# Graph network with GCN aggregation and multi-head edge attention

A Trainium2 kernel in raw Bass, and a series of changes to it. Each change is traced through the code, then its result is given.

The kernel lays 103125 edges out in 832 steps of 128 edges (`lay_out_edges`), sorts them under a run-time flag, and then runs passes over 52 turns of 16 steps each. In `gcn_pass` and `score_pass` the gpsimd engine gathers node rows by `B.index_ring`. `gcn_pass` and `value_pass` add rows per destination block with one-hot matmuls into PSUM sums that `clear_sums` has started, and `segment_softmax` finds each destination's maximum with forward and backward scans along the edges and subtracts it before the exponential. Each engine has its own program inside an `nc.Block()`. Named semaphores order the engines, each with a running base that `advance` moves by the increments made, and `link` counts the vector engine's chained instructions on one of them.

## The inputs

The reference program's inputs, by name, type and shape:

~~~text
x: float32 [3125, 128]
src: int32 [103125]
dst: int32 [103125]
edge_weight: float32 [103125]
L0_gnn_Wq: float32 [128, 128]
L0_gnn_bq: float32 [128]
L0_gnn_Wk: float32 [128, 128]
L0_gnn_bk: float32 [128]
L0_gnn_Wv: float32 [128, 128]
L0_gnn_bv: float32 [128]
L0_gnn_Wo: float32 [128, 128]
L0_gnn_bo: float32 [128]
L0_gnn_ln1_g: float32 [128]
L0_gnn_ln1_b: float32 [128]
L0_gnn_W1: float32 [128, 512]
L0_gnn_b1: float32 [512]
L0_gnn_W2: float32 [512, 128]
L0_gnn_b2: float32 [128]
L0_gnn_ln2_g: float32 [128]
L0_gnn_ln2_b: float32 [128]
L1_gnn_W_self: float32 [2, 128, 128]
L1_gnn_b_self: float32 [2, 128]
L1_gnn_W_neigh: float32 [2, 128, 128]
L1_gnn_b_neigh: float32 [2, 128]
L1_gnn_layer_bias: float32 [2, 128]
L1_gnn_W_agg: float32 [128, 128]
L1_gnn_b_agg: float32 [128]
L2_gnn_W1l: float32 [128, 128]
L2_gnn_b1l: float32 [128]
L2_gnn_W1r: float32 [128, 128]
L2_gnn_b1r: float32 [128]
L2_gnn_a1: float32 [4, 32]
L2_gnn_c1: float32 [128]
L2_gnn_g1: float32 [128]
L2_gnn_be1: float32 [128]
L2_gnn_W2l: float32 [128, 128]
L2_gnn_b2l: float32 [128]
L2_gnn_W2r: float32 [128, 128]
L2_gnn_b2r: float32 [128]
L2_gnn_a2: float32 [4, 32]
L2_gnn_c2: float32 [128]
L2_gnn_g2: float32 [128]
L2_gnn_be2: float32 [128]
L2_gnn_W3l: float32 [128, 128]
L2_gnn_b3l: float32 [128]
L2_gnn_W3r: float32 [128, 128]
L2_gnn_b3r: float32 [128]
L2_gnn_a3: float32 [1, 128]
L2_gnn_c3: float32 [128]
L2_gnn_g3: float32 [128]
L2_gnn_be3: float32 [128]
L3_gnn_W: float32 [128, 128]
L3_gnn_b: float32 [128]
L3_gnn_gamma: float32 [128]
L3_gnn_beta: float32 [128]
~~~

## The kernel

This version passes the check below. Parts that the changes do not touch are left out, as marked.

~~~python
from contextlib import ExitStack
import concourse.bass as bass
import concourse.mybir as mybir
F32 = mybir.dt.float32
I32 = mybir.dt.int32
ALU = mybir.AluOpType
ACT = mybir.ActivationFunctionType
X_AXIS = mybir.AxisListType.X
P = 128
N_NODES = 3125
N_EDGES = 103125
D = 128
BLOCKS = -(-N_NODES // P)
GROUP = 4
WIDE = GROUP * D
GROUPS = -(-BLOCKS // GROUP)
BLOCKS_PAD = GROUPS * GROUP
NODES_PAD = BLOCKS_PAD * P
FULL_BLOCKS = N_NODES // P
LAST_NODES = N_NODES - FULL_BLOCKS * P
CHUNKS = -(-N_EDGES // P)
BODY = 16
TURNS = -(-(CHUNKS + BLOCKS - 1) // BODY)
STEPS = TURNS * BODY
STEP_GROUPS = STEPS // GROUP
BODY_GROUPS = BODY // GROUP
HALF = BODY // 2
STEP_COLS = -(-STEPS // P)
STEPS_PAD = STEP_COLS * P
EDGES_PER_ROW = CHUNKS + 2
TABLE_CHUNKS = EDGES_PER_ROW
FULL_ROWS = N_EDGES // EDGES_PER_ROW
LAST_EDGES = N_EDGES - FULL_ROWS * EDGES_PER_ROW
NO_NODE = 2 * 4096
EXTRA = 9
COLUMNS = 8 * 512
PARTS = 3
PART_COLS = PARTS * EXTRA
PART_WIDE = 128
EXTRA_SPLIT = 10
EXTRA_AT = BLOCKS * D
EXTRA_REST_AT = 7 * 512
assert EXTRA_AT + (EXTRA_SPLIT - 1) * PART_COLS + PART_WIDE <= EXTRA_REST_AT
assert EXTRA_REST_AT + (BLOCKS - EXTRA_SPLIT - 1) * PART_COLS + PART_WIDE <= COLUMNS
BIG = 1e30
SLOPE = 0.2
LN_EPS = 1e-5
# ... lines 48 to 50 left out
    def at(self, n):
        return n + self.base
    def advance(self, n):
        self.base += n
class Builder:
# ... lines 56 to 59 left out
    def sb(self, ctx, name, shape, dt=F32):
        self.names += 1
        return ctx.enter_context(self.nc.sbuf_tensor(f"{name}_{self.names}", shape, dt))
    def dram(self, name, shape, dt=F32):
        return self.nc.dram_tensor(f"scratch_{name}", shape, dt).ap()
# ... lines 65 to 67 left out
    def count(self, name):
        if name not in self.counts:
            self.counts[name] = Count(self.ctx.enter_context(self.nc.semaphore(f"s_{name}")))
        return self.counts[name]
# ... lines 72 to 84 left out
def over_groups(t):
    return t.rearrange("p (k d) -> p k d", d=D)
# ... lines 87 to 128 left out
def matmul_step(name, B, parts, after):
# ... lines 130 to 136 left out
    return (name, "tensor", after, mm)
def add_row_step(name, dst, src, row, op, after):
    def f(eng, g):
        r = row[:, :].rearrange("p (o d) -> p o d", o=1).to_broadcast([P, GROUP, D])
        return eng.tensor_tensor(over_groups(grp(dst, g)), over_groups(grp(src, g)), r, op)
    return (name, "vector", after, f)
def add_step(name, dst, a, b, after, op=ALU.add):
    return (name, "vector", after, lambda eng, g: eng.tensor_tensor(grp(dst, g), grp(a, g), grp(b, g), op))
def scale_heads_step(name, dst, src, factor, heads, after):
    n = GROUP * heads
    def f(eng, g):
# ... lines 148 to 150 left out
    return (name, "vector", after, f)
def leaky_step(name, dst, src, after):
    return (name, "vector", after, lambda eng, g: eng.scalar_tensor_tensor(
        out=grp(dst, g), in0=grp(src, g), scalar=SLOPE, in1=grp(src, g), op0=ALU.mult, op1=ALU.max))
def layernorm_steps(B, name, dst, src, after, gamma=None, beta=None):
    st, mv, rs = B.ln_stats, B.ln_mean_var, B.ln_rstd
    def stats(eng, g):
# ... lines 158 to 177 left out
    def centre(eng, g):
# ... lines 179 to 182 left out
        return ins
    def scale(eng, g):
        for k in range(GROUP):
            c, _, rstd = block_of(g, k)
# ... lines 187 to 199 left out
def load(B, pairs):
    landed = B.count("load")
    with B.nc.Block() as block:
        @block.sync
        def _(eng):
            for dst, src in pairs:
                eng.dma_start(dst, src, allow_slow_non_contiguous=True).then_inc(landed.sem, 16)
            eng.wait_ge(landed.sem, landed.at(16 * len(pairs)))
    landed.advance(16 * len(pairs))
def store(B, pairs):
    load(B, pairs)
def turn_weights(B, pairs):
    pe, act = B.count("turn_pe"), B.count("turn_act")
    with B.nc.Block() as block:
        @block.tensor
        def _(eng):
            for j, (_, src) in enumerate(pairs):
                eng.transpose(B.ps[:, j * 512:j * 512 + D], src, B.ident[:, :]).then_inc(pe.sem, 1)
        @block.scalar
        def _(eng):
            for j, (dst, _) in enumerate(pairs):
                eng.wait_ge(pe.sem, pe.at(j + 1))
                eng.activation(dst, B.ps[:, j * 512:j * 512 + D], ACT.Copy).then_inc(act.sem, 1)
    pe.advance(len(pairs))
    act.advance(len(pairs))
def backwards(row):
    return row[:, ::-1]
def sort_edges_if_needed(B, tab, dst_f, step_f, ones):
# ... lines 228 to 235 left out
    with ExitStack() as ctx:
# ... lines 237 to 250 left out
        with nc.Block() as block:
            @block.sync
            def _(eng):
                eng.wait_ge(ve.sem, ve.at(1))
                flat = tab["dst"].tensor
                eng.dma_start(follow[0:P - 1, :], bass.AP(tensor=flat, offset=1, ap=[[EDGES_PER_ROW, P - 1], [1, EDGES_PER_ROW]])
                              ).then_inc(dma.sem, 16)
                eng.dma_start(follow[P - 1:P, 0:EDGES_PER_ROW - 1],
                              bass.AP(tensor=flat, offset=1 + (P - 1) * EDGES_PER_ROW,
                                      ap=[[EDGES_PER_ROW, 1], [1, EDGES_PER_ROW - 1]])).then_inc(dma.sem, 16)
            @block.vector
            def _(eng):
                link = Chain(eng, ve)
                link(eng.memset(follow[:, :], NO_NODE))
                eng.memset(zero[:, :], 0.0)
                eng.wait_ge(dma.sem, dma.at(32))
                link(eng.tensor_tensor(falls[:, :], follow[:, :], dst_f[:, :], ALU.is_lt))
                link(eng.tensor_reduce(n_falls[:, :], falls[:, :], X_AXIS, ALU.add))
                eng.tensor_copy(edge_p[:, :], step_f[:, 0:1])
                eng.tensor_scalar(before[:, :], B.iota[:, :], step_f[:, 0:1], None, ALU.is_lt)
                eng.tensor_scalar(after[:, :], B.iota[:, :], step_f[:, 0:1], None, ALU.is_gt)
                eng.wait_ge(pe.sem, pe.at(1))
                link(eng.tensor_scalar(flag[:, :], B.ps[:, 0:1], 1.0, None, ALU.min))
            @block.tensor
            def _(eng):
                eng.wait_ge(ve.sem, ve.at(3))
                eng.matmul(B.ps[:, 0:1], ones[:, :], n_falls[:, :], start=True, stop=True).then_inc(pe.sem, 1)
        ve.advance(4)
# ... lines 279 to 282 left out
        def ts(dst, a, s1, s2, op1, op2=None):
            return ("vector", 1, lambda e, c: e.tensor_scalar(dst[:, :], a[:, :], s1, s2, op1, *([op2] if op2 else [])))
        def total_of(dst, src):
            return ("vector", 1, lambda e, c: e.tensor_reduce(dst[:, :], src[:, :], X_AXIS, ALU.add))
        def dma_step(make):
            return ("sync", 16, lambda e, c: e.dma_start(*make(c), allow_slow_non_contiguous=True))
        def scatter(table, index, src):
            return ("gpsimd", 1, lambda e, c: e.indirect_dma_start(
                table[:, :], bass.IndirectOffsetOnAxis(ap=index[:, 0:1], axis=0), src[:, :], None))
# ... lines 292 to 329 left out
        def program(which):
            def run(eng):
                unsorted = eng.value_load(flag[0:1, 0:1], min_val=0, max_val=1)
                with eng.If(unsorted):
# ... lines 334 to 336 left out
                    for moved, (steps, turns) in zip(moved_in, phases):
                        per = sum(n for _, n, _ in steps)
                        moves_per = sum(16 for e, _, _ in steps if e == "gpsimd")
                        def turn(c):
                            done, m = at, 0
                            for e, n, emit in steps:
# ... lines 343 to 366 left out
def lay_out_edges(B):
# ... lines 368 to 372 left out
    L = STEPS * P
# ... lines 374 to 376 left out
    with ExitStack() as ctx:
# ... lines 378 to 395 left out
        local = B.sb(ctx, "local", [P, STEP_COLS, P])
        key = B.sb(ctx, "key", [P, STEP_COLS, P])
        key_next = B.sb(ctx, "key_next", [P, STEP_COLS, P])
        halo = B.sb(ctx, "halo", [1, 2])
        reg_f = B.sb(ctx, "reg_f", [1, STEPS_PAD])
        far = B.sb(ctx, "far", [1, STEPS_PAD])
        ones = B.sb(ctx, "ones", [P, P])
        ve, po, pe, dma = (B.count(n) for n in ("edge_ve", "edge_po", "edge_pe", "edge_dma"))
        gat = B.count("edge_gather")
        dst_in = B.count("edge_dst")
        act = B.count("edge_act")
        kept = [B.count(f"kept{q}") for q in range(BODY_GROUPS)]
        with nc.Block() as block:
            @block.vector
            def _(eng):
                eng.memset(full["src"][:, :], 0)
                eng.memset(full["dst"][:, :], NO_NODE)
                eng.memset(full["w"][:, :], 0.0)
                eng.memset(ones[:, :], 1.0)
                eng.memset(B.x[:, :], 0.0)
                eng.memset(B.eps[:, :], LN_EPS)
                eng.memset(B.zeros[:, :], 0.0)
                eng.memset(halo[:, 0:1], BIG)
                eng.memset(halo[:, 1:2], -2.0 * NO_NODE * BIG)
                eng.memset(B.ident[:, :], 0.0).then_inc(ve.sem, 1)
            @block.gpsimd
            def _(eng):
                eng.iota(iota_i[:, :], [[1, P]], base=0, channel_multiplier=0)
                eng.iota(step_i[:, :], [[P, STEP_COLS]], base=0, channel_multiplier=1)
                eng.iota(block_i[:, :], [[1, BLOCKS - 1]], base=1, channel_multiplier=0)
                eng.wait_ge(ve.sem, ve.at(1))
                eng.affine_select(out=B.ident[:, :], in_=B.ident[:, :], compare_op=ALU.not_equal, fill=1.0,
                                  base=0, pattern=[[-1, P]], channel_multiplier=1)
        ve.advance(1)
        with nc.Block() as block:
            @block.sync
            def _(eng):
                n = 0
                for k in ("dst", "src", "w"):
                    t, v = full[k], flat[k]
                    here = dst_in if k == "dst" else dma
                    eng.dma_start(t[0:FULL_ROWS, :], v[0:FULL_ROWS * EDGES_PER_ROW].rearrange(
                        "(p j) -> p j", j=EDGES_PER_ROW)).then_inc(here.sem, 16)
                    eng.dma_start(t[FULL_ROWS:FULL_ROWS + 1, 0:LAST_EDGES],
                                  v[FULL_ROWS * EDGES_PER_ROW:N_EDGES].rearrange(
                                      "(p j) -> p j", p=1)).then_inc(here.sem, 16)
                    if here is dma:
                        n += 2
                eng.dma_start(over_groups(B.x[:, 0:FULL_BLOCKS * D]),
                              ins["x"][0:FULL_BLOCKS * P, :].rearrange("(b p) d -> p b d", p=P)
                              ).then_inc(dma.sem, 16)
                eng.dma_start(B.x[0:LAST_NODES, FULL_BLOCKS * D:(FULL_BLOCKS + 1) * D],
                              ins["x"][FULL_BLOCKS * P:N_NODES, :]).then_inc(dma.sem, 16)
                n += 2
                eng.wait_ge(dst_in.sem, dst_in.at(32))
                eng.wait_ge(dma.sem, dma.at(16 * n))
                for q, (k, t) in enumerate(full.items()):
                    whole = bass.AP(tensor=tab[k].tensor, offset=0, ap=[[EDGES_PER_ROW, P], [1, EDGES_PER_ROW]])
                    eng.dma_start(whole, t[:, :]).then_inc(kept[q].sem, 16)
                eng.dma_start(bass.AP(tensor=keys, offset=0, ap=[[1, 1], [1, 1]]), halo[:, 0:1]).then_inc(kept[3].sem, 16)
                eng.dma_start(bass.AP(tensor=keys, offset=L + 1, ap=[[1, 1], [1, 1]]), halo[:, 1:2]).then_inc(dma.sem, 16)
                n += 1
                eng.wait_ge(dma.sem, dma.at(16 * n))
                for c in kept:
                    eng.wait_ge(c.sem, c.at(16))
            @block.vector
            def _(eng):
                link = Chain(eng, ve)
                eng.wait_ge(dst_in.sem, dst_in.at(32))
                link(eng.tensor_copy(dst_f[:, :], full["dst"][:, :]))
                eng.tensor_copy(B.iota[:, :], iota_i[:, :])
                eng.tensor_copy(step_f[:, :], step_i[:, :])
                link(eng.tensor_copy(edge_of_block[:, :], block_i[:, :]))
                link(eng.tensor_scalar(first_step[:, :], edge_of_block[:, :], float(P), None, ALU.mult))
                with eng.Fori(0, BLOCKS - 1) as b:
                    eng.wait_ge(ve.sem, ve.at(3) + b)
                    eng.tensor_scalar(junk[:, :], dst_f[:, :], first_step[:, bass.ds(b, 1)], 0.0, ALU.is_lt,
                                      ALU.add, accum_out=below[:, bass.ds(b, 1)]).then_inc(ve.sem, 1)
                eng.wait_ge(pe.sem, pe.at(1))
                link.n += BLOCKS - 1
                link(eng.tensor_copy(start_i[:, :], B.ps[:, 0:BLOCKS - 1]))
                link(eng.tensor_scalar(start_i[:, :], start_i[:, :], 7, None, ALU.arith_shift_right))
                link(eng.tensor_copy(first_step[:, :], start_i[:, :]))
                link(eng.tensor_tensor(first_step[:, :], first_step[:, :], edge_of_block[:, :], ALU.add))
                link(eng.tensor_tensor(
                    entered[:, :, :],
                    first_step[:, :].rearrange("p (o b) -> p o b", o=1).to_broadcast([P, STEP_COLS, BLOCKS - 1]),
                    step_f[:, :].rearrange("p (s o) -> p s o", o=1).to_broadcast([P, STEP_COLS, BLOCKS - 1]),
                    ALU.is_le))
                link(eng.tensor_reduce(block_f[:, :], entered[:, :, :], X_AXIS, ALU.add))
                link(eng.tensor_tensor(chunk_f[:, :], step_f[:, :], block_f[:, :], ALU.subtract))
                link(eng.tensor_scalar(chunk_f[:, :], chunk_f[:, :], float(TABLE_CHUNKS - 1), None, ALU.min))
                link(eng.tensor_copy(chunk_i[:, :], chunk_f[:, :]))
                link(eng.tensor_scalar(base_f[:, :], block_f[:, :], float(P), None, ALU.mult))
            @block.tensor
            def _(eng):
                eng.wait_ge(ve.sem, ve.at(3 + BLOCKS - 1))
                eng.matmul(B.ps[:, 0:BLOCKS - 1], ones[:, :], below[:, :], start=True, stop=True).then_inc(pe.sem, 1)
        dst_in.advance(32)
        dma.advance(16 * (2 * 2 + 2 + 1))
        for c in kept:
            c.advance(16)
        ve.advance(3 + BLOCKS - 1 + 10)
        pe.advance(1)
        sort_edges_if_needed(B, tab, dst_f, step_f, ones)
        with nc.Block() as block:
            @block.gpsimd
            def _(eng):
                n = 0
                for k in tab:
                    for c in range(STEP_COLS):
                        eng.indirect_dma_start(rows[k][:, c, :], None, tab[k][:, :],
                                               bass.IndirectOffsetOnAxis(ap=chunk_i[:, c:c + 1], axis=0)
                                               ).then_inc(gat.sem, 16)
                        n += 1
                eng.dma_start(block_of_step.rearrange("(c p) -> p c", p=P), block_f[:, :],
                              allow_slow_non_contiguous=True).then_inc(gat.sem, 16)
                n += 1
                eng.wait_ge(gat.sem, gat.at(16 * n))
        gat.advance(16 * (3 * STEP_COLS + 1))
        with nc.Block() as block:
            @block.sync
            def _(eng):
                eng.dma_start(reg_f[:, :], block_of_step.rearrange("(o s) -> o s", o=1)).then_inc(dma.sem, 16)
                eng.wait_ge(ve.sem, ve.at(4))
                for c in range(STEP_COLS):
                    m = min(P, STEPS - c * P)
                    eng.dma_start(bass.AP(tensor=keys, offset=1 + c * P * P, ap=[[P, m], [1, P]]),
                                  key[0:m, c, :]).then_inc(dma.sem, 16)
                eng.wait_ge(dma.sem, dma.at(16 * (1 + STEP_COLS)))
                for c in range(STEP_COLS):
                    m = min(P, STEPS - c * P)
                    eng.dma_start(key_next[0:m, c, :],
                                  bass.AP(tensor=keys, offset=2 + c * P * P, ap=[[P, m], [1, P]])).then_inc(dma.sem, 16)
            @block.vector
            def _(eng):
                link = Chain(eng, ve)
                eng.tensor_copy(src_f[:, :, :], rows["src"][:, :, :])
                eng.memset(key_next[:, :, :], 0.0)
                base = base_f[:, :].rearrange("p (c o) -> p c o", o=1).to_broadcast([P, STEP_COLS, P])
                link(eng.tensor_tensor(local[:, :, :], rows["dst"][:, :, :], base, ALU.subtract))
                link(eng.tensor_scalar(local[:, :, :], local[:, :, :], -0.5, P - 0.5, ALU.max, ALU.min))
                link(eng.tensor_tensor(key[:, :, :], local[:, :, :], base, ALU.add))
                link(eng.tensor_scalar(key[:, :, :], key[:, :, :], -BIG, None, ALU.mult))
                eng.wait_ge(dma.sem, dma.at(16 * (1 + 2 * STEP_COLS)))
                link(eng.tensor_tensor(key_next[:, :, :], key[:, :, :], key_next[:, :, :], ALU.not_equal))
                columns = B.columns[:, :].rearrange("p (i c s) -> p i c s", c=2, s=BODY)
                of_block = reg_f[:, 0:STEPS].rearrange("p (i s) -> p i s", s=BODY)
                beyond = far[:, 0:STEPS].rearrange("p (i s) -> p i s", s=BODY)
                link(eng.tensor_scalar(columns[:, :, 0, :], of_block, float(D), None, ALU.mult))
                link(eng.tensor_scalar(beyond, of_block, float(EXTRA_SPLIT),
                                       float(EXTRA_REST_AT - EXTRA_AT - EXTRA_SPLIT * PART_COLS), ALU.is_ge, ALU.mult))
                link(eng.tensor_scalar(of_block, of_block, float(PART_COLS), float(EXTRA_AT), ALU.mult, ALU.add))
                link(eng.tensor_tensor(columns[:, :, 1, :], of_block, beyond, ALU.add))
            @block.tensor
            def _(eng):
                eng.wait_ge(ve.sem, ve.at(2))
                for j, t in enumerate((src_f, local, rows["w"])):
                    if j == 2:
                        eng.wait_ge(act.sem, act.at(1))
                    for c in range(STEP_COLS):
                        at = (j % 2) * 1024 + c * P
                        ins = eng.transpose(B.ps[:, at:at + P], t[:, c, :], B.ident[:, :])
                    ins.then_inc(pe.sem, 1)
                eng.wait_ge(act.sem, act.at(2))
                eng.wait_ge(ve.sem, ve.at(5))
                for c in range(STEP_COLS):
                    ins = eng.transpose(B.ps[:, 1024 + c * P:1024 + (c + 1) * P], key_next[:, c, :], B.ident[:, :])
                ins.then_inc(pe.sem, 1)
            @block.scalar
            def _(eng):
                for j, t in enumerate((B.edge_src, B.edge_local, B.edge_weight, B.edge_last)):
                    eng.wait_ge(pe.sem, pe.at(j + 1))
                    at = (j % 2) * 1024
                    eng.activation(t[:, :], B.ps[:, at:at + STEPS_PAD], ACT.Copy).then_inc(act.sem, 1)
        ve.advance(9)
        dma.advance(16 * (1 + 2 * STEP_COLS))
# ... lines 573 to 578 left out
class ColumnRegisters:
    def __init__(self, B, eng, with_extras=False):
        self.B, self.eng, self.tables = B, eng, 2 if with_extras else 1
        self.regs = [eng.alloc_register(f"column{B.fresh()}") for j in range(self.tables * BODY)]
    def load(self, turn):
        self.eng.load(self.regs, self.B.columns[0:1, bass.ds(turn * (2 * BODY), self.tables * BODY)])
        top = (BLOCKS - 1) * D, COLUMNS - PART_WIDE
        values = [self.eng.snap(r, donate=True, min_val=0, max_val=top[j // BODY]) for j, r in enumerate(self.regs)]
        return values[:BODY], values[BODY:]
    def free(self):
        for r in self.regs:
            self.eng.free_register(r)
def gather_rows(B, eng, slots, table, width, s, sems):
    eng.indirect_dma_start(slots[:, s * width:(s + 1) * width], None, table,
                           bass.IndirectOffsetOnAxis(ap=B.index_ring[:, s:s + 1], axis=0)
                           ).then_inc(sems[s].sem, 16)
def clear_sums(B, eng):
    for b in range(8):
        eng.matmul(B.bank(b), B.zeros[:, 0:P], B.zeros[:, :], start=True, stop=True, skip_group_check=True)
def gcn_pass(B, table):
    nc = B.nc
    with ExitStack() as ctx:
# ... lines 601 to 605 left out
        with nc.Block() as block:
            @block.scalar
            def _(eng):
                with eng.Fori(0, TURNS) as i:
                    for h in range(2):
                        eng.wait_ge(used.sem, used.at(h + 1) + i * 2)
                        eng.activation(B.index_ring[:, h * HALF:(h + 1) * HALF],
                                       B.edge_src[:, bass.ds(i * BODY + h * HALF, HALF)], ACT.Copy
                                       ).then_inc(index.sem, 1)
            @block.gpsimd
            def _(eng):
                with eng.Fori(0, TURNS) as i:
                    for h in range(2):
                        eng.wait_ge(index.sem, index.at(h + 1) + i * 2)
                        eng.sem_inc(wait_holder.sem, 1)
                        for s in range(h * HALF, (h + 1) * HALF):
                            gather_rows(B, eng, rows, table, D, s, landed)
            @block.vector
            def _(eng):
                with eng.Fori(0, TURNS) as i:
                    for h in range(2):
                        eng.wait_ge(used.sem, used.at(h + 1) + i * 2)
                        for s in range(h * HALF, (h + 1) * HALF):
                            t = i * BODY + s
                            ins = eng.tensor_scalar(hot[:, s, :], B.iota[:, :], B.edge_local[:, bass.ds(t, 1)],
                                                    B.edge_weight[:, bass.ds(t, 1)], ALU.is_equal, ALU.mult)
                        ins.then_inc(hot_made.sem, 1)
            @block.tensor
            def _(eng):
                eng.sem_inc(used.sem, 2)
                clear_sums(B, eng)
                columns = ColumnRegisters(B, eng)
                with eng.Fori(0, TURNS) as i:
                    sum_at, _ = columns.load(i)
                    for h in range(2):
                        eng.wait_ge(hot_made.sem, hot_made.at(h + 1) + i * 2)
                        for k in range(HALF):
                            s = h * HALF + k
                            eng.wait_ge(landed[s].sem, landed[s].at(16) + i * 16)
                            ins = eng.matmul(B.ps[:, bass.ds(sum_at[s], D)], hot[:, s, :],
                                             rows[:, s * D:(s + 1) * D], start=False, stop=True,
                                             skip_group_check=True)
                        ins.then_inc(used.sem, 1)
                columns.free()
# ... lines 650 to 654 left out
def score_pass(B, table, width, heads, queries, att, logits):
    nc = B.nc
    dim = D // heads
    with ExitStack() as ctx:
# ... lines 659 to 671 left out
        with nc.Block() as block:
            @block.gpsimd
            def _(eng):
                with eng.Fori(0, TURNS) as i:
                    for h in range(2):
                        eng.wait_ge(index.sem, index.at(h + 1) + i * 2)
                        for q in range(2 * h, 2 * h + 2):
                            eng.wait_ge(kept[q].sem, kept[q].at(0) + i * 16)
                            eng.sem_inc(wait_holder.sem, 1)
                            for s in range(q * GROUP, (q + 1) * GROUP):
                                gather_rows(B, eng, rows, table, width, s, landed)
            @block.sync
            def _(eng):
                with eng.Fori(0, TURNS) as i:
                    for q in range(BODY_GROUPS):
                        for s in range(q * GROUP, (q + 1) * GROUP):
                            eng.wait_ge(landed[s].sem, landed[s].at(16) + i * 16)
                        eng.dma_start(over_groups(B.spool[bass.ds((i * BODY_GROUPS + q) * P, P), :]),
                                      group_rows(q, width - D)).then_inc(kept[q].sem, 16)
                for q in range(BODY_GROUPS):
                    eng.wait_ge(kept[q].sem, kept[q].at(16 * TURNS))
            @block.scalar
            def _(eng):
                with eng.Fori(0, TURNS) as i:
                    for q in range(BODY_GROUPS):
                        if q % 2 == 0:
                            h = q // 2
                            eng.wait_ge(zed.sem, zed.at((2 * h + 2) * per) + i * (BODY_GROUPS * per))
                            eng.activation(B.index_ring[:, h * HALF:(h + 1) * HALF],
                                           B.edge_src[:, bass.ds(i * BODY + h * HALF, HALF)], ACT.Copy
                                           ).then_inc(index.sem, 1)
                        n = i * BODY_GROUPS + q
                        eng.wait_ge(turned.sem, turned.at(3) + n)
                        eng.wait_ge(asked.sem, asked.at(1) + n)
                        eng.activation(hot_t[:, q % 2, :], B.bank(q % 2), ACT.Copy).then_inc(hot_kept.sem, 1)
            @block.vector
            def _(eng):
# ... lines 709 to 713 left out
                with eng.Fori(0, TURNS) as i:
                    for q in range(BODY_GROUPS):
# ... lines 716 to 718 left out
                        for s in range(q * GROUP, (q + 1) * GROUP):
                            eng.wait_ge(landed[s].sem, landed[s].at(16) + i * 16)
                        zz = z[:, q % 2, :]
                        query = B.bank(2 + q % 2)
# ... lines 723 to 770 left out
def segment_softmax(B, heads, scale, logits, extra, with_max):
    nc = B.nc
    slices = min(P // heads, 64)
    R = heads * slices
    per_slice = STEPS // slices
    L = per_slice * P
    batch = per_slice // 13
    n_batch = per_slice // batch
    BW = batch * P
    keys = B.keys.tensor
    with ExitStack() as ctx:
        lt = B.sb(ctx, "lt", [R, L])
        fw = B.sb(ctx, "fw", [R, L])
        key = B.sb(ctx, "keyrow", [R, L + 2])
        reset = B.sb(ctx, "reset", [R, L + 1], mybir.dt.bfloat16)
        ends = B.sb(ctx, "ends", [R, 4])
        end_keys = B.sb(ctx, "end_keys", [R, 2])
        row = B.sb(ctx, "row", [1, 4 * R + 1])
        open_f = B.sb(ctx, "open_f", [1, R + 1])
        open_b = B.sb(ctx, "open_b", [1, R + 1])
        pen = B.sb(ctx, "pen", [1, 2 * R])
        carry_row = B.sb(ctx, "carry_row", [1, 2 * R])
        carry = B.sb(ctx, "carry", [R, 2])
        stage = B.sb(ctx, "stage", [P, 2, batch * R])
        pe, act, ve, dma, staged = (B.count(n) for n in ("seg_pe", "seg_act", "seg_ve", "seg_dma", "seg_staged"))
        lg = logits[:, 0:STEPS * heads].rearrange("p (s t h) -> p t h s", s=slices, h=heads)
        ex = extra[:, :].rearrange("p (s t c) -> p t c s", s=slices, c=EXTRA)
        chain_n = 15
        ops = 2 if with_max else 1
        with nc.Block() as block:
            @block.sync
            def _(eng):
                for h in range(heads):
                    eng.dma_start(key[h * slices:(h + 1) * slices, :],
                                  bass.AP(tensor=keys, offset=0, ap=[[L, slices], [1, L + 2]])).then_inc(dma.sem, 16)
            @block.tensor
            def _(eng):
                for j in range(n_batch):
                    if j >= 7:
                        eng.wait_ge(act.sem, act.at(j - 6))
                    eng.wait_ge(staged.sem, staged.at(j + 1))
                    for m in range(batch):
# ... lines 813 to 815 left out
                    ins.then_inc(pe.sem, 1)
                eng.wait_ge(ve.sem, ve.at(4))
                eng.wait_ge(act.sem, act.at(n_batch))
                for c in range(4):
                    ins = eng.transpose(B.ps[0:1, c * 128:c * 128 + R], ends[:, c:c + 1], B.ident[0:R, 0:R])
                ins.then_inc(pe.sem, 1)
                eng.wait_ge(ve.sem, ve.at(12))
                for c in range(2):
                    ins = eng.transpose(B.ps[0:R, 512 + c:512 + c + 1], carry_row[:, c * R:(c + 1) * R],
                                        B.ident[0:1, 0:1])
                ins.then_inc(pe.sem, 1)
                eng.wait_ge(ve.sem, ve.at(chain_n))
                for j in range(n_batch):
                    if j >= 7:
                        eng.wait_ge(ve.sem, ve.at(chain_n + (j - 6) * ops))
                    for m in range(batch):
                        at = (j % 7) * 512 + m * P
                        g = j * batch + m
                        ins = eng.transpose(B.ps[:, at:at + R], lt[:, g * P:(g + 1) * P], B.ident[0:R, 0:R])
                    ins.then_inc(pe.sem, 1)
            @block.scalar
            def _(eng):
                for j in range(n_batch):
                    eng.wait_ge(pe.sem, pe.at(j + 1))
                    eng.activation(lt[:, j * BW:(j + 1) * BW], B.ps[0:R, (j % 7) * 512:(j % 7) * 512 + BW],
                                   ACT.Copy).then_inc(act.sem, 1)
                eng.wait_ge(ve.sem, ve.at(4))
                eng.activation(fw[:, :], key[:, 1:L + 1], ACT.Identity, bias=end_keys[:, 0:1]).then_inc(act.sem, 1)
                eng.wait_ge(act.sem, act.at(n_batch + 1))
                eng.activation(key[:, 1:L + 1], key[:, 1:L + 1], ACT.Identity, bias=end_keys[:, 1:2], scale=-1.0
                               ).then_inc(act.sem, 1)
                for j in range(n_batch):
                    t = slice(j * batch, (j + 1) * batch)
                    eng.wait_ge(ve.sem, ve.at(chain_n + (j + 1) * ops))
                    eng.activation(ex[:, t, 0:heads, :], lg[:, t, :, :], ACT.Exp, scale=scale
                                   ).then_inc(act.sem, 1)
            @block.vector
            def _(eng):
                link = Chain(eng, ve)
                eng.memset(open_f[:, 0:1], -BIG)
# ... lines 856 to 859 left out
                for j in range(n_batch):
                    if j >= 2:
                        eng.wait_ge(pe.sem, pe.at(j - 1))
                    eng.tensor_copy(stage[:, j % 2, :].rearrange("p (t h s) -> p t h s", t=batch, h=heads),
                                    lg[:, j * batch:(j + 1) * batch, :, :]).then_inc(staged.sem, 1)
                eng.wait_ge(dma.sem, dma.at(16 * heads))
                link(eng.tensor_tensor(reset[:, :], key[:, 1:L + 2], key[:, 0:L + 1], ALU.subtract))
                eng.tensor_tensor(ends[:, 2:3], key[:, L:L + 1], key[:, 1:2], ALU.subtract)
                eng.tensor_copy(ends[:, 3:4], reset[:, 0:1])
                eng.tensor_scalar(end_keys[:, 0:1], key[:, 1:2], -1.0, None, ALU.mult)
                eng.tensor_copy(end_keys[:, 1:2], key[:, L:L + 1])
                eng.wait_ge(act.sem, act.at(n_batch))
                link(eng.tensor_tensor_scan(fw[:, :], reset[:, 0:L], lt[:, :], -BIG, ALU.add, ALU.max))
                link(eng.tensor_tensor_scan(backwards(lt[:, :]), backwards(reset[:, 1:L + 1]), backwards(fw[:, :]),
                                            -BIG, ALU.add, ALU.max))
                eng.tensor_copy(ends[:, 0:1], fw[:, L - 1:L])
                link(eng.tensor_copy(ends[:, 1:2], lt[:, 0:1]))
                eng.wait_ge(pe.sem, pe.at(n_batch + 1))
                link(eng.tensor_copy(row[:, 0:4 * R].rearrange("p (c r) -> p c r", c=4),
                                     B.ps[0:1, 0:512].rearrange("p (c r) -> p c r", c=4)[:, :, 0:R]))
# ... lines 880 to 882 left out
                link(eng.tensor_tensor(pen[:, R:2 * R], going_on_next, through, ALU.add))
                link(eng.tensor_tensor_scan(open_f[:, 1:R + 1], pen[:, 0:R], fwd_end, -BIG, ALU.add, ALU.max))
                link(eng.tensor_tensor_scan(backwards(open_b[:, 0:R]), backwards(pen[:, R:2 * R]),
                                            backwards(bwd_end), -BIG, ALU.add, ALU.max))
                link(eng.tensor_tensor(carry_row[:, 0:R], open_f[:, 0:R], going_on, ALU.add))
                link(eng.tensor_tensor(carry_row[:, R:2 * R], open_b[:, 1:R + 1], going_on_next, ALU.add))
                link(eng.tensor_scalar(carry_row[:, :], carry_row[:, :], -BIG, None, ALU.max))
                eng.wait_ge(pe.sem, pe.at(n_batch + 2))
                link(eng.tensor_copy(carry[:, :], B.ps[0:R, 512:514]))
                eng.wait_ge(act.sem, act.at(n_batch + 1))
                link(eng.scalar_tensor_tensor(out=lt[:, :], in0=fw[:, :], scalar=carry[:, 0:1], in1=lt[:, :],
                                              op0=ALU.add, op1=ALU.max))
                eng.wait_ge(act.sem, act.at(n_batch + 2))
                link(eng.scalar_tensor_tensor(out=lt[:, :], in0=key[:, 1:L + 1], scalar=carry[:, 1:2], in1=lt[:, :],
                                              op0=ALU.add, op1=ALU.max))
                assert link.n == chain_n
                last = B.edge_last[:, 0:STEPS].rearrange("p (s t o) -> p t o s", s=slices, o=1)
                for j in range(n_batch):
                    eng.wait_ge(pe.sem, pe.at(n_batch + 3 + j))
                    t = slice(j * batch, (j + 1) * batch)
                    top = B.ps[:, (j % 7) * 512:(j % 7) * 512 + 512].rearrange(
                        "p (t q) -> p t q", q=P)[:, 0:batch, 0:R].rearrange("p t (h s) -> p t h s", h=heads)
                    if with_max:
                        eng.tensor_tensor(ex[:, t, heads:2 * heads, :], top,
                                          last[:, t, :, :].to_broadcast([P, batch, heads, slices]),
                                          ALU.mult).then_inc(ve.sem, 1)
                    eng.tensor_tensor(lg[:, t, :, :], lg[:, t, :, :], top, ALU.subtract).then_inc(ve.sem, 1)
        pe.advance(2 * n_batch + 2)
        act.advance(2 * n_batch + 2)
        ve.advance(chain_n + n_batch * ops)
        dma.advance(16 * heads)
        staged.advance(n_batch)
def value_pass(B, heads, extra, extra_width):
    nc = B.nc
    dim = D // heads
    BF16 = mybir.dt.bfloat16
    with ExitStack() as ctx:
        vals = B.sb(ctx, "vals", [P, BODY_GROUPS, WIDE])
# ... lines 921 to 933 left out
        with nc.Block() as block:
            @block.sync
            def _(eng):
                with eng.Fori(0, TURNS) as i:
                    for q in range(BODY_GROUPS):
                        n = i * BODY_GROUPS + q
                        eng.wait_ge(mixed.sem, mixed.at(1) + n)
                        eng.dma_start(vals[:, q, :], B.spool[bass.ds(n * P, P), :]).then_inc(loaded[q].sem, 16)
            @block.scalar
            def _(eng):
                eng.wait_ge(blank.sem, blank.at(1))
                with eng.Fori(0, TURNS) as i:
                    for q in range(BODY_GROUPS):
                        n = i * BODY_GROUPS + q
                        eng.wait_ge(used.sem, used.at(1) + n)
                        eng.activation(part(q, 0), extras_of(n), ACT.Copy).then_inc(halved.sem, 1)
                        eng.wait_ge(hot_made.sem, hot_made.at(1) + n)
                        eng.activation(hot_b[:, q, :, :], hot[:, q, :, :], ACT.Copy).then_inc(halved.sem, 1)
                        eng.wait_ge(split.sem, split.at(1) + n * 2)
                        eng.activation(part(q, 1), rest[:, q, :, 0:extra_width], ACT.Copy).then_inc(halved.sem, 1)
            @block.gpsimd
            def _(eng):
                with eng.Fori(0, TURNS) as i:
                    for q in range(BODY_GROUPS):
                        n = i * BODY_GROUPS + q
                        eng.wait_ge(halved.sem, halved.at(1) + n * 3)
                        eng.tensor_tensor(rest[:, q, :, 0:extra_width], extras_of(n), part(q, 0), ALU.subtract
                                          ).then_inc(split.sem, 1)
                        eng.wait_ge(halved.sem, halved.at(3) + n * 3)
                        eng.tensor_tensor(part(q, 2), rest[:, q, :, 0:extra_width], part(q, 1), ALU.subtract
                                          ).then_inc(split.sem, 1)
            @block.vector
            def _(eng):
                eng.memset(B.extra_sums[:, :, :], 1.0)
                eng.memset(parts[:, :, :, :], 0.0).then_inc(blank.sem, 1)
                eng.sem_inc(mixed.sem, BODY_GROUPS)
                with eng.Fori(0, TURNS) as i:
                    for q in range(BODY_GROUPS):
                        n = i * BODY_GROUPS + q
                        eng.wait_ge(used.sem, used.at(1) + n)
                        one_hot(B, eng, hot[:, q, :, :], n * GROUP).then_inc(hot_made.sem, 1)
                        eng.wait_ge(loaded[q].sem, loaded[q].at(16) + i * 16)
                        f = extra[:, bass.ds(n * (GROUP * EXTRA), GROUP * EXTRA)].rearrange(
                            "p (k c) -> p k c", c=EXTRA)[:, :, 0:heads].rearrange(
                            "p k (h o) -> p k h o", o=1).to_broadcast([P, GROUP, heads, dim])
                        eng.tensor_tensor(mix[:, q, :].rearrange("p (k h d) -> p k h d", k=GROUP, h=heads),
                                          vals[:, q, :].rearrange("p (k h d) -> p k h d", k=GROUP, h=heads),
                                          f, ALU.mult).then_inc(mixed.sem, 1)
            @block.tensor
            def _(eng):
                eng.sem_inc(used.sem, BODY_GROUPS)
                clear_sums(B, eng)
                columns = ColumnRegisters(B, eng, with_extras=True)
                with eng.Fori(0, TURNS) as i:
                    sum_at, extra_at = columns.load(i)
                    for q in range(BODY_GROUPS):
                        n = i * BODY_GROUPS + q
                        eng.wait_ge(halved.sem, halved.at(2) + n * 3)
                        eng.wait_ge(split.sem, split.at(2) + n * 2)
                        eng.wait_ge(mixed.sem, mixed.at(BODY_GROUPS + 1) + n)
                        for k in range(GROUP):
                            s = q * GROUP + k
                            eng.matmul(B.ps[:, bass.ds(sum_at[s], D)], hot[:, q, k, :],
                                       mix[:, q, k * D:(k + 1) * D], start=False, stop=True,
                                       skip_group_check=True)
                            ins = eng.matmul(B.ps[:, bass.ds(extra_at[s], PART_WIDE)], hot_b[:, q, k, :], parts[:, q, k, :],
                                             start=False, stop=True, skip_group_check=True)
                        ins.then_inc(used.sem, 1)
                columns.free()
# ... lines 1003 to 1239 left out
def build(nc, ins, out):
    with ExitStack() as ctx:
        B = Builder(nc, ctx, ins, out)
        B.ps = ctx.enter_context(nc.psum_tensor("sums", [P, 8 * 512], F32))
# ... lines 1244 to 1265 left out
def kernel(**inputs):
# ... lines 1267 to 1271 left out
    for name, value in inputs.items():
        a = np.ascontiguousarray(value)
        arrays["in_" + name] = a
        handles[name] = nc.dram_tensor("in_" + name, a.shape, mybir.dt.from_np(a.dtype), kind="ExternalInput").ap()
    out = nc.dram_tensor("out", (N_NODES, D), F32, kind="ExternalOutput").ap()
# ... lines 1277 to 1280 left out
~~~

## The check

Each version is built for the chip and then run in the instruction-level simulator with its race detector on. The run must end, and the outputs must be finite and agree with the reference within bounds. A version can fail by a data race (a PSUM bank conflict among them), a semaphore race, a deadlock, NaN or inf, wrong values, a read of memory that it has not written, or a refusal by the build. The simulator fills memory that was never written with NaN and refuses most reads of bytes that still belong to an earlier tile.

## Change 1, to the kernel above

~~~diff
--- before.py
+++ after.py
@@ -784,7 +784,6 @@
         key = B.sb(ctx, "keyrow", [R, L + 2])
         reset = B.sb(ctx, "reset", [R, L + 1], mybir.dt.bfloat16)
         ends = B.sb(ctx, "ends", [R, 4])
-        end_keys = B.sb(ctx, "end_keys", [R, 2])
         row = B.sb(ctx, "row", [1, 4 * R + 1])
         open_f = B.sb(ctx, "open_f", [1, R + 1])
         open_b = B.sb(ctx, "open_b", [1, R + 1])
@@ -795,7 +794,7 @@
         pe, act, ve, dma, staged = (B.count(n) for n in ("seg_pe", "seg_act", "seg_ve", "seg_dma", "seg_staged"))
         lg = logits[:, 0:STEPS * heads].rearrange("p (s t h) -> p t h s", s=slices, h=heads)
         ex = extra[:, :].rearrange("p (s t c) -> p t c s", s=slices, c=EXTRA)
-        chain_n = 15
+        chain_n = 17
         ops = 2 if with_max else 1
         with nc.Block() as block:
             @block.sync
@@ -839,11 +838,6 @@
                     eng.wait_ge(pe.sem, pe.at(j + 1))
                     eng.activation(lt[:, j * BW:(j + 1) * BW], B.ps[0:R, (j % 7) * 512:(j % 7) * 512 + BW],
                                    ACT.Copy).then_inc(act.sem, 1)
-                eng.wait_ge(ve.sem, ve.at(4))
-                eng.activation(fw[:, :], key[:, 1:L + 1], ACT.Identity, bias=end_keys[:, 0:1]).then_inc(act.sem, 1)
-                eng.wait_ge(act.sem, act.at(n_batch + 1))
-                eng.activation(key[:, 1:L + 1], key[:, 1:L + 1], ACT.Identity, bias=end_keys[:, 1:2], scale=-1.0
-                               ).then_inc(act.sem, 1)
                 for j in range(n_batch):
                     t = slice(j * batch, (j + 1) * batch)
                     eng.wait_ge(ve.sem, ve.at(chain_n + (j + 1) * ops))
@@ -866,8 +860,6 @@
                 link(eng.tensor_tensor(reset[:, :], key[:, 1:L + 2], key[:, 0:L + 1], ALU.subtract))
                 eng.tensor_tensor(ends[:, 2:3], key[:, L:L + 1], key[:, 1:2], ALU.subtract)
                 eng.tensor_copy(ends[:, 3:4], reset[:, 0:1])
-                eng.tensor_scalar(end_keys[:, 0:1], key[:, 1:2], -1.0, None, ALU.mult)
-                eng.tensor_copy(end_keys[:, 1:2], key[:, L:L + 1])
                 eng.wait_ge(act.sem, act.at(n_batch))
                 link(eng.tensor_tensor_scan(fw[:, :], reset[:, 0:L], lt[:, :], -BIG, ALU.add, ALU.max))
                 link(eng.tensor_tensor_scan(backwards(lt[:, :]), backwards(reset[:, 1:L + 1]), backwards(fw[:, :]),
@@ -889,11 +881,11 @@
                 link(eng.tensor_scalar(carry_row[:, :], carry_row[:, :], -BIG, None, ALU.max))
                 eng.wait_ge(pe.sem, pe.at(n_batch + 2))
                 link(eng.tensor_copy(carry[:, :], B.ps[0:R, 512:514]))
-                eng.wait_ge(act.sem, act.at(n_batch + 1))
+                link(eng.tensor_scalar(fw[:, :], key[:, 1:L + 1], key[:, 1:2], None, ALU.subtract))
                 link(eng.scalar_tensor_tensor(out=lt[:, :], in0=fw[:, :], scalar=carry[:, 0:1], in1=lt[:, :],
                                               op0=ALU.add, op1=ALU.max))
-                eng.wait_ge(act.sem, act.at(n_batch + 2))
-                link(eng.scalar_tensor_tensor(out=lt[:, :], in0=key[:, 1:L + 1], scalar=carry[:, 1:2], in1=lt[:, :],
+                link(eng.tensor_scalar(fw[:, :], key[:, 1:L + 1], -1.0, key[:, L:L + 1], ALU.mult, ALU.add))
+                link(eng.scalar_tensor_tensor(out=lt[:, :], in0=fw[:, :], scalar=carry[:, 1:2], in1=lt[:, :],
                                               op0=ALU.add, op1=ALU.max))
                 assert link.n == chain_n
                 last = B.edge_last[:, 0:STEPS].rearrange("p (s t o) -> p t o s", s=slices, o=1)
@@ -908,7 +900,7 @@
                                           ALU.mult).then_inc(ve.sem, 1)
                     eng.tensor_tensor(lg[:, t, :, :], lg[:, t, :, :], top, ALU.subtract).then_inc(ve.sem, 1)
         pe.advance(2 * n_batch + 2)
-        act.advance(2 * n_batch + 2)
+        act.advance(2 * n_batch)
         ve.advance(chain_n + n_batch * ops)
         dma.advance(16 * heads)
         staged.advance(n_batch)
~~~

The change moves the two full-row computations on `key` from the scalar engine to the vector engine, writes both results into `fw`, and drops `end_keys`. Two things are to be checked: whether `fw` is overwritten only after its last reader has finished at each step, and whether `chain_n` and `act.advance(2 * n_batch)` match the increments made and the values that the other engines wait for.

`fw` is first written by the forward `tensor_tensor_scan`. Its readers are the backward scan and `eng.tensor_copy(ends[:, 0:1], fw[:, L - 1:L])`. The tensor engine transposes `ends` after `ve.at(4)`, and the vector engine waits for `pe.at(n_batch + 1)` and `pe.at(n_batch + 2)` before the new `tensor_scalar` writes `fw`, so both readers are done. The second `tensor_scalar` follows the `scalar_tensor_tensor` that read the first difference. All four stand in `link`, which already orders the backward scan behind the forward scan whose `fw` it reads. No printed line writes `key` after its load any more, so both differences come from the loaded keys.

Two linked instructions are added, so the 15 that `assert link.n == chain_n` counted become 17. They come after the copy into `carry`, increment 13, so `ve.at(4)` and `ve.at(12)` mark the same instructions, and `ve.at(chain_n)` marks the last write of `lt`. The scalar engine now makes `n_batch` copies and `n_batch` exponentials, which is `2 * n_batch`. No remaining wait on `act` asks for more than `act.at(n_batch)`.

Verdict: it passes the check.

Result: the version passed the check.

## Change 2, on top of change 1

~~~diff
--- before.py
+++ after.py
@@ -402,7 +402,6 @@
         ones = B.sb(ctx, "ones", [P, P])
         ve, po, pe, dma = (B.count(n) for n in ("edge_ve", "edge_po", "edge_pe", "edge_dma"))
         gat = B.count("edge_gather")
-        dst_in = B.count("edge_dst")
         act = B.count("edge_act")
         kept = [B.count(f"kept{q}") for q in range(BODY_GROUPS)]
         with nc.Block() as block:
@@ -431,23 +430,20 @@
             @block.sync
             def _(eng):
                 n = 0
-                for k in ("dst", "src", "w"):
-                    t, v = full[k], flat[k]
-                    here = dst_in if k == "dst" else dma
+                for k, t in full.items():
+                    v = flat[k]
                     eng.dma_start(t[0:FULL_ROWS, :], v[0:FULL_ROWS * EDGES_PER_ROW].rearrange(
-                        "(p j) -> p j", j=EDGES_PER_ROW)).then_inc(here.sem, 16)
+                        "(p j) -> p j", j=EDGES_PER_ROW)).then_inc(dma.sem, 16)
                     eng.dma_start(t[FULL_ROWS:FULL_ROWS + 1, 0:LAST_EDGES],
                                   v[FULL_ROWS * EDGES_PER_ROW:N_EDGES].rearrange(
-                                      "(p j) -> p j", p=1)).then_inc(here.sem, 16)
-                    if here is dma:
-                        n += 2
+                                      "(p j) -> p j", p=1)).then_inc(dma.sem, 16)
+                    n += 2
                 eng.dma_start(over_groups(B.x[:, 0:FULL_BLOCKS * D]),
                               ins["x"][0:FULL_BLOCKS * P, :].rearrange("(b p) d -> p b d", p=P)
                               ).then_inc(dma.sem, 16)
                 eng.dma_start(B.x[0:LAST_NODES, FULL_BLOCKS * D:(FULL_BLOCKS + 1) * D],
                               ins["x"][FULL_BLOCKS * P:N_NODES, :]).then_inc(dma.sem, 16)
                 n += 2
-                eng.wait_ge(dst_in.sem, dst_in.at(32))
                 eng.wait_ge(dma.sem, dma.at(16 * n))
                 for q, (k, t) in enumerate(full.items()):
                     whole = bass.AP(tensor=tab[k].tensor, offset=0, ap=[[EDGES_PER_ROW, P], [1, EDGES_PER_ROW]])
@@ -458,10 +454,13 @@
                 eng.wait_ge(dma.sem, dma.at(16 * n))
                 for c in kept:
                     eng.wait_ge(c.sem, c.at(16))
+        dma.advance(16 * (3 * 2 + 2 + 1))
+        for c in kept:
+            c.advance(16)
+        with nc.Block() as block:
             @block.vector
             def _(eng):
                 link = Chain(eng, ve)
-                eng.wait_ge(dst_in.sem, dst_in.at(32))
                 link(eng.tensor_copy(dst_f[:, :], full["dst"][:, :]))
                 eng.tensor_copy(B.iota[:, :], iota_i[:, :])
                 eng.tensor_copy(step_f[:, :], step_i[:, :])
@@ -491,10 +490,6 @@
             def _(eng):
                 eng.wait_ge(ve.sem, ve.at(3 + BLOCKS - 1))
                 eng.matmul(B.ps[:, 0:BLOCKS - 1], ones[:, :], below[:, :], start=True, stop=True).then_inc(pe.sem, 1)
-        dst_in.advance(32)
-        dma.advance(16 * (2 * 2 + 2 + 1))
-        for c in kept:
-            c.advance(16)
         ve.advance(3 + BLOCKS - 1 + 10)
         pe.advance(1)
         sort_edges_if_needed(B, tab, dst_f, step_f, ones)
~~~

The change removes `dst_in`, counts all edge loads on `dma`, and moves the vector and tensor work into a second `nc.Block()` after the loads and table stores. Two things are to be checked: whether `full["dst"]` has landed before `tensor_copy` reads it into `dst_f` without a semaphore wait, and whether `dma.advance(16 * (3 * 2 + 2 + 1))` equals the increments that the first block makes on `dma`.

Both loads of `full["dst"]` now increment `dma`. In the first block the sync engine waits for `dma.at(16 * n)` with n = 8, which is 128. That is the exact sum of six edge loads and two loads of `B.x`, so it is reached only when each of them has posted all 16. The table stores follow, then a wait for 144 and for every `kept`. The sync program leaves the block after that.

A block boundary orders the engines in this kernel. The gpsimd engine writes `iota_i` in one block, and `eng.tensor_copy(B.iota[:, :], iota_i[:, :])` reads it in a later one with no wait on the gpsimd engine between. The copy into `dst_f` stands in the second block, so it starts after the loads have landed.

The increments on `dma` in the first block are 3 * 2 edge loads, 2 loads of `B.x` and one store of `halo[:, 1:2]`: nine times 16, or 144, the amount advanced. The other halo store counts on `kept[3]` and the three table stores on `kept[0]` to `kept[2]`, so each takes 16. The first block does not touch `ve` or `pe`.

Verdict: it passes the check.

Result: the version passed the check.

## Change 3, on top of change 2

~~~diff
--- before.py
+++ after.py
@@ -779,6 +779,7 @@
         key = B.sb(ctx, "keyrow", [R, L + 2])
         reset = B.sb(ctx, "reset", [R, L + 1], mybir.dt.bfloat16)
         ends = B.sb(ctx, "ends", [R, 4])
+        end_keys = B.sb(ctx, "end_keys", [R, 2])
         row = B.sb(ctx, "row", [1, 4 * R + 1])
         open_f = B.sb(ctx, "open_f", [1, R + 1])
         open_b = B.sb(ctx, "open_b", [1, R + 1])
@@ -789,7 +790,7 @@
         pe, act, ve, dma, staged = (B.count(n) for n in ("seg_pe", "seg_act", "seg_ve", "seg_dma", "seg_staged"))
         lg = logits[:, 0:STEPS * heads].rearrange("p (s t h) -> p t h s", s=slices, h=heads)
         ex = extra[:, :].rearrange("p (s t c) -> p t c s", s=slices, c=EXTRA)
-        chain_n = 17
+        chain_n = 15
         ops = 2 if with_max else 1
         with nc.Block() as block:
             @block.sync
@@ -855,6 +856,8 @@
                 link(eng.tensor_tensor(reset[:, :], key[:, 1:L + 2], key[:, 0:L + 1], ALU.subtract))
                 eng.tensor_tensor(ends[:, 2:3], key[:, L:L + 1], key[:, 1:2], ALU.subtract)
                 eng.tensor_copy(ends[:, 3:4], reset[:, 0:1])
+                eng.tensor_scalar(end_keys[:, 0:1], key[:, 1:2], -1.0, None, ALU.mult)
+                eng.tensor_copy(end_keys[:, 1:2], key[:, L:L + 1])
                 eng.wait_ge(act.sem, act.at(n_batch))
                 link(eng.tensor_tensor_scan(fw[:, :], reset[:, 0:L], lt[:, :], -BIG, ALU.add, ALU.max))
                 link(eng.tensor_tensor_scan(backwards(lt[:, :]), backwards(reset[:, 1:L + 1]), backwards(fw[:, :]),
@@ -876,11 +879,11 @@
                 link(eng.tensor_scalar(carry_row[:, :], carry_row[:, :], -BIG, None, ALU.max))
                 eng.wait_ge(pe.sem, pe.at(n_batch + 2))
                 link(eng.tensor_copy(carry[:, :], B.ps[0:R, 512:514]))
-                link(eng.tensor_scalar(fw[:, :], key[:, 1:L + 1], key[:, 1:2], None, ALU.subtract))
+                eng.wait_ge(act.sem, act.at(n_batch + 1))
                 link(eng.scalar_tensor_tensor(out=lt[:, :], in0=fw[:, :], scalar=carry[:, 0:1], in1=lt[:, :],
                                               op0=ALU.add, op1=ALU.max))
-                link(eng.tensor_scalar(fw[:, :], key[:, 1:L + 1], -1.0, key[:, L:L + 1], ALU.mult, ALU.add))
-                link(eng.scalar_tensor_tensor(out=lt[:, :], in0=fw[:, :], scalar=carry[:, 1:2], in1=lt[:, :],
+                eng.wait_ge(act.sem, act.at(n_batch + 2))
+                link(eng.scalar_tensor_tensor(out=lt[:, :], in0=key[:, 1:L + 1], scalar=carry[:, 1:2], in1=lt[:, :],
                                               op0=ALU.add, op1=ALU.max))
                 assert link.n == chain_n
                 last = B.edge_last[:, 0:STEPS].rearrange("p (s t o) -> p t o s", s=slices, o=1)
@@ -895,7 +898,7 @@
                                           ALU.mult).then_inc(ve.sem, 1)
                     eng.tensor_tensor(lg[:, t, :, :], lg[:, t, :, :], top, ALU.subtract).then_inc(ve.sem, 1)
         pe.advance(2 * n_batch + 2)
-        act.advance(2 * n_batch)
+        act.advance(2 * n_batch + 2)
         ve.advance(chain_n + n_batch * ops)
         dma.advance(16 * heads)
         staged.advance(n_batch)
~~~

The change brings back `end_keys` and the vector engine's two waits on `act`, removes the two `tensor_scalar` writes of `fw`, and sets `chain_n` to 15. Two things are to be checked: whether the scalar engine can bring `act` to `act.at(n_batch + 2)` before it needs further progress of `ve`, and whether `fw` and `key` hold the key differences when the two `scalar_tensor_tensor` instructions read them.

In the version it starts from, the scalar program is two loops with nothing between them. The first makes `n_batch` increments of `act`, one for each copy into `lt`. The second opens with `eng.wait_ge(ve.sem, ve.at(chain_n + (j + 1) * ops))`, which for j = 0 is 15 + `ops`, that is 16 or 17. So increment `n_batch + 1` of `act` is the first exponential, and it needs `ve` past 15.

The vector chain ends at 15, and its last two links are the `scalar_tensor_tensor` instructions. After the copy into `carry` it has made 13 and stops at `eng.wait_ge(act.sem, act.at(n_batch + 1))`. It waits for the scalar engine. The scalar engine waits for links 14 and 15 and the work after them. The tensor engine stands at `ve.at(chain_n)`, also 15. No other engine increments `act` or `ve`, so the circle is closed.

At the second place `fw` still holds the forward scan and `key` the loaded keys, since no line forms the differences. `act.advance(2 * n_batch + 2)` also counts two increments that nobody makes. The vector engine parks before either matters.

Verdict: it deadlocks.

Result: the version deadlocked.

~~~text
DeadlockException: Deadlock detected!
simulate(): machine quiescent with 53 timeline(s) still parked — deadlock:
  core 0 I-1706: parked on DeviceAcquire { device: Engine { engine: PE, component: WAIT_STAGE }, role: OTHER, parts: DeviceParts { mask: 65535, mode: 0 } }
  core 0 I-1706: parked on SemWait { wait: SyncWait { sync_type: semaphore, id: 147, ant_name: Some("s_seg_ve"), wait_mode: sem_ge_imm, wait_value: Some(15), wait_reg: None }, receive_overhead_ns: 29 }
  core 0 I-1707: parked on DeviceAcquire { device: Engine { engine: PE, component: WAIT_STAGE }, role: OTHER, parts: DeviceParts { mask: 65535, mode: 0 } }
  core 0 I-1708: parked on DeviceAcquire { device: Engine { engine: PE, component: WAIT_STAGE }, role: OTHER, parts: DeviceParts { mask: 65535, mode: 0 } }
[cut]
~~~

## Change 4, to the kernel above

~~~diff
--- before.py
+++ after.py
@@ -431,23 +431,20 @@
             @block.sync
             def _(eng):
                 n = 0
-                for k in ("dst", "src", "w"):
-                    t, v = full[k], flat[k]
-                    here = dst_in if k == "dst" else dma
+                for k, t in full.items():
+                    v = flat[k]
                     eng.dma_start(t[0:FULL_ROWS, :], v[0:FULL_ROWS * EDGES_PER_ROW].rearrange(
-                        "(p j) -> p j", j=EDGES_PER_ROW)).then_inc(here.sem, 16)
+                        "(p j) -> p j", j=EDGES_PER_ROW)).then_inc(dma.sem, 16)
                     eng.dma_start(t[FULL_ROWS:FULL_ROWS + 1, 0:LAST_EDGES],
                                   v[FULL_ROWS * EDGES_PER_ROW:N_EDGES].rearrange(
-                                      "(p j) -> p j", p=1)).then_inc(here.sem, 16)
-                    if here is dma:
-                        n += 2
+                                      "(p j) -> p j", p=1)).then_inc(dma.sem, 16)
+                    n += 2
                 eng.dma_start(over_groups(B.x[:, 0:FULL_BLOCKS * D]),
                               ins["x"][0:FULL_BLOCKS * P, :].rearrange("(b p) d -> p b d", p=P)
                               ).then_inc(dma.sem, 16)
                 eng.dma_start(B.x[0:LAST_NODES, FULL_BLOCKS * D:(FULL_BLOCKS + 1) * D],
                               ins["x"][FULL_BLOCKS * P:N_NODES, :]).then_inc(dma.sem, 16)
                 n += 2
-                eng.wait_ge(dst_in.sem, dst_in.at(32))
                 eng.wait_ge(dma.sem, dma.at(16 * n))
                 for q, (k, t) in enumerate(full.items()):
                     whole = bass.AP(tensor=tab[k].tensor, offset=0, ap=[[EDGES_PER_ROW, P], [1, EDGES_PER_ROW]])
@@ -458,10 +455,13 @@
                 eng.wait_ge(dma.sem, dma.at(16 * n))
                 for c in kept:
                     eng.wait_ge(c.sem, c.at(16))
+        dma.advance(16 * (3 * 2 + 2 + 1))
+        for c in kept:
+            c.advance(16)
+        with nc.Block() as block:
             @block.vector
             def _(eng):
                 link = Chain(eng, ve)
-                eng.wait_ge(dst_in.sem, dst_in.at(32))
                 link(eng.tensor_copy(dst_f[:, :], full["dst"][:, :]))
                 eng.tensor_copy(B.iota[:, :], iota_i[:, :])
                 eng.tensor_copy(step_f[:, :], step_i[:, :])
@@ -491,10 +491,6 @@
             def _(eng):
                 eng.wait_ge(ve.sem, ve.at(3 + BLOCKS - 1))
                 eng.matmul(B.ps[:, 0:BLOCKS - 1], ones[:, :], below[:, :], start=True, stop=True).then_inc(pe.sem, 1)
-        dst_in.advance(32)
-        dma.advance(16 * (2 * 2 + 2 + 1))
-        for c in kept:
-            c.advance(16)
         ve.advance(3 + BLOCKS - 1 + 10)
         pe.advance(1)
         sort_edges_if_needed(B, tab, dst_f, step_f, ones)
~~~

The change counts the `dst` loads on `dma` with the others, removes the waits on `dst_in`, and puts the vector and tensor work in a second `nc.Block()`. Two things are to be checked: whether the first block ends only after `full["dst"]` has landed for the copy into `dst_f`, and whether the advances of `dma` and `kept` equal the increments made on them.

The sync program of the first block issues six edge loads, two for each entry of `full`, and two loads of `B.x`, all counted on `dma`. Its next line waits for `dma.at(16 * n)` with n = 8. Eight transfers of 16 give exactly 128, so no transfer can be missing when the wait passes. The program ends behind further waits for 144 and for each `kept`, so the sync engine reaches the end of the block with `full["dst"]` landed.

The vector program that copies `full["dst"]` into `dst_f` belongs to the next block. The kernel already relies on that boundary: the vector memset of `full["dst"]` in the opening block precedes the sync engine's loads into it in the next block, with no named semaphore between them.

On `dma` the block makes 6 + 2 increments and one for `halo[:, 1:2]`, so 9 * 16 = 144 matches `16 * (3 * 2 + 2 + 1)`. Three table stores and the store of `halo[:, 0:1]` put 16 on each of the four `kept` counts, and each advances by 16. `dst_in` is still created, but no printed line increments it or waits on it, so its base stays right.

Verdict: it passes the check.

Result: the version passed the check.

## Change 5, to the kernel above

~~~diff
--- before.py
+++ after.py
@@ -447,7 +447,6 @@
                 eng.dma_start(B.x[0:LAST_NODES, FULL_BLOCKS * D:(FULL_BLOCKS + 1) * D],
                               ins["x"][FULL_BLOCKS * P:N_NODES, :]).then_inc(dma.sem, 16)
                 n += 2
-                eng.wait_ge(dst_in.sem, dst_in.at(32))
                 eng.wait_ge(dma.sem, dma.at(16 * n))
                 for q, (k, t) in enumerate(full.items()):
                     whole = bass.AP(tensor=tab[k].tensor, offset=0, ap=[[EDGES_PER_ROW, P], [1, EDGES_PER_ROW]])
~~~

The change removes the sync engine's wait for `dst_in.at(32)`, which stood before the stores of `full` into `tab`, and keeps its wait on `dma`. Two things are to be checked: whether both loads of `full["dst"]` are complete before the store to `tab["dst"]` reads it, and whether `dst_in` has reached the count that `dst_in.advance(32)` assumes by the end of the block.

The two loads of `full["dst"]` are the first transfers that the sync engine issues in this block, and they count on `dst_in`. One covers `FULL_ROWS` = 127 partitions and the other one row of `LAST_EDGES` = 509 elements. Both numbers are prime. The Trainium skill's page "DMA: Bandwidth & Descriptors" gives such a transfer the largest engine count up to 16 that divides its slowest dimension of size above 1, taken from the lowest-numbered engines. That is engine 0 alone, for the loads of `src` and `w` too.

The same page states that an engine's semaphore increment lands only after every earlier write from that engine. The remaining wait is `dma.at(16 * n)` with n = 6, which is 96. That is the whole sum of the four `src` and `w` loads and two of `B.x`, so it includes engine 0's increments from loads queued behind those of `dst`. Both `dst` loads have landed when the store to `tab["dst"]` is issued.

`dst_in` receives 2 * 16 = 32. The vector program of this block still has `eng.wait_ge(dst_in.sem, dst_in.at(32))` before its copy into `dst_f`, so the count is there before the block ends and `dst_in.advance(32)` is exact.

Verdict: it passes the check.

Result: the version passed the check.

## Change 6, on top of change 5

~~~diff
--- before.py
+++ after.py
@@ -457,6 +457,10 @@
                 eng.wait_ge(dma.sem, dma.at(16 * n))
                 for c in kept:
                     eng.wait_ge(c.sem, c.at(16))
+        dma.advance(16 * (3 * 2 + 2 + 1))
+        for c in kept:
+            c.advance(16)
+        with nc.Block() as block:
             @block.vector
             def _(eng):
                 link = Chain(eng, ve)
@@ -490,10 +494,6 @@
             def _(eng):
                 eng.wait_ge(ve.sem, ve.at(3 + BLOCKS - 1))
                 eng.matmul(B.ps[:, 0:BLOCKS - 1], ones[:, :], below[:, :], start=True, stop=True).then_inc(pe.sem, 1)
-        dst_in.advance(32)
-        dma.advance(16 * (2 * 2 + 2 + 1))
-        for c in kept:
-            c.advance(16)
         ve.advance(3 + BLOCKS - 1 + 10)
         pe.advance(1)
         sort_edges_if_needed(B, tab, dst_f, step_f, ones)
~~~

The change moves the vector and tensor work into a second `nc.Block()`, advances `dma` by `16 * (3 * 2 + 2 + 1)` before it, and removes `dst_in.advance(32)`. Two things are to be checked: whether the advance of `dma` equals the increments that the first block makes on it, and whether the store to `tab["dst"]` reads `full["dst"]` only after the loads counted on `dst_in` have landed.

In the first block the `dst` loads still go to `dst_in`, because `here` is `dma` only for `src` and `w`. On `dma` come four edge loads, two loads of `B.x` and the store of `halo[:, 1:2]`: 7 * 16 = 112. The advance is 16 * 9 = 144, so the base of `dma` stands 32 above the semaphore.

The store to `tab["dst"]` is safe. The loads of 127 rows and of 509 elements each run on DMA engine 0, as those of `src` and `w` do, and the wait for 96 includes that engine's later strongly ordered increments. The vector engine keeps its wait for `dst_in.at(32)`.

`sort_edges_if_needed` comes next. Its vector program makes link 1, the memset of `follow`, and waits for `dma.at(32)`. The lines that name its counts are left out; with `dma` the same count as in `lay_out_edges`, that value is now 176. The sync engine issues two loads there, which bring the semaphore to 144, and goes to the end of the block. The tensor engine waits for `ve.at(3)`, two links behind the vector's wait. The gpsimd and sync engines cannot leave the block without those two, and any further increment of `dma` lies behind that boundary. The circle is closed.

Verdict: it deadlocks.

Result: the version deadlocked.

~~~text
DeadlockException: Deadlock detected!
simulate(): machine quiescent with 15 timeline(s) still parked — deadlock:
  Core 0: PL waits for PE, PE waits for DVE, DVE waits for SP, SP waits for PL.
  The program has branches, so an instruction said to be still to come may never run.
  Core 0: PL is stuck at I-223 (EventSemaphore, just before kernel.py:332): barrier_Pool_Activation_PE_DVE_SP_gather (Sem96) is 2 and must be >= 4. PE I-216 (Drain, just before kernel.py:332) would add 1, but comes 2 instructions after I-210, where PE is stuck; 185 more instructions would add to it.
  Core 0: PE is stuck at I-210 (Matmult, kernel.py:277): s_edge_ve (Sem100) i
~~~
